# Tensor-engine layout turns in `turn` and `node_phase`: identity products replaced by the transpose instruction, and the wait ahead of the node output bank

A Trainium2 kernel in raw Bass, reviewed for correctness before it was run.

## The reference

~~~python
import numpy as np
import jax
import jax.numpy as jnp
def _softmax(x, axis=-1):
    return jax.nn.softmax(x, axis=axis)
def _gelu(x):
    return jax.nn.gelu(x, approximate=True)
def _silu(x):
    return jax.nn.silu(x)
def _sigmoid(x):
    return jax.nn.sigmoid(x)
def _layernorm(x, axis=-1, eps=1e-05):
    m = jnp.mean(x, axis=axis, keepdims=True)
    v = jnp.var(x, axis=axis, keepdims=True)
    return (x - m) / jnp.sqrt(v + eps)
def _scatter_add(tgt, idx, src, axis=0):
    return tgt.at[idx].add(src)
def _segment_sum(src, seg, n):
    return jax.ops.segment_sum(src, seg, n)
kernel_name = 'mk_gnn_resnorm_d4_gnn_r8_8b0f88'
def setup_inputs(seed: int=0):
    np.random.seed(seed)
    _w = jnp.asarray
    def _rec_inputs():
        import jax
        import jax.numpy as jnp
        _gk = jax.random.key(seed)
        x = -0.0005121 + 1.001 * jax.random.normal(jax.random.fold_in(_gk, 1), (12500, 32), jnp.float32)
        _s = jax.random.randint(jax.random.fold_in(_gk, 2), (100000,), 0, 12500, jnp.int32)
        _d = jax.random.randint(jax.random.fold_in(_gk, 3), (100000,), 0, 12500, jnp.int32)
        _loop = jnp.arange(12500, dtype=jnp.int32)
        src = jnp.concatenate([_s, _d, _loop])
        dst = jnp.concatenate([_d, _s, _loop])
        _o = jnp.argsort(dst, stable=True)
        src = src[_o]
        dst = dst[_o]
        edge_attr_3 = jax.random.uniform(jax.random.fold_in(_gk, 11), (212500, 3), jnp.float32, 0.0, 1)
        return (x, src, dst, edge_attr_3)
    x, src, dst, edge_attr_3 = _rec_inputs()
    def _L0_gnn_setup():
        import jax, jax.numpy as jnp
        import numpy as np
        N = 12500
        E = 200000
        IN_C, HID_C, OUT_C = (32, 64, 32)
        def _gin_conv(x, src, dst, W_a, b_a, W_b, b_b):
            agg = jax.ops.segment_sum(x[src], dst, num_segments=N)
            h = agg + x
            h = jax.nn.relu(h @ W_a + b_a)
            return h @ W_b + b_b
        key = jax.random.key(seed)
        ks = jax.random.split(key, 10)
        x = jax.random.normal(ks[0], (N, IN_C), dtype=jnp.float32)
        edge_index = jax.random.randint(ks[1], (2, E), 0, N, dtype=jnp.int64)
        def lin(k, fan_in, fan_out):
            kw, kb = jax.random.split(k)
            bound = 1.0 / np.sqrt(fan_in)
            W = jax.random.uniform(kw, (fan_in, fan_out), minval=-bound, maxval=bound, dtype=jnp.float32)
            b = jax.random.uniform(kb, (fan_out,), minval=-bound, maxval=bound, dtype=jnp.float32)
            return (W, b)
        W1, b1 = lin(ks[2], IN_C, HID_C)
        W2, b2 = lin(ks[3], HID_C, HID_C)
        W3, b3 = lin(ks[4], HID_C, HID_C)
        W4, b4 = lin(ks[5], HID_C, OUT_C)
        return {'x': x, 'edge_index': edge_index, 'W1': W1, 'b1': b1, 'W2': W2, 'b2': b2, 'W3': W3, 'b3': b3, 'W4': W4, 'b4': b4}
    _L0_gnn_all = _L0_gnn_setup()
    _L0_gnn_in = {k: v for k, v in _L0_gnn_all.items() if k in ('W1', 'b1', 'W2', 'b2', 'W3', 'b3', 'W4', 'b4')}
    del _L0_gnn_all
    def _L1_gnn_setup():
        import jax, jax.numpy as jnp
        import numpy as np
        K = 2
        N_NODES = 12500
        N_EDGES = 200000
        D_FEAT = 32
        key = jax.random.key(seed)
        k1, k2 = jax.random.split(key)
        x = jax.random.normal(k1, (N_NODES, D_FEAT), dtype=jnp.float32)
        edge_index = jax.random.randint(k2, (2, N_EDGES), 0, N_NODES, dtype=jnp.int32)
        return {'x': x, 'edge_index': edge_index}
    _L1_gnn_all = _L1_gnn_setup()
    _L1_gnn_in = {k: v for k, v in _L1_gnn_all.items() if k in ()}
    del _L1_gnn_all
    def _L2_gnn_setup():
        import jax, jax.numpy as jnp
        import numpy as np
        N = 6250
        E = 200000
        C = 32
        KS = 4
        DIM = 3
        K3 = KS ** DIM
        NEG = 0.01
        EPS = 1e-05
        _BITS = np.array([[s >> d & 1 for d in range(DIM)] for s in range(2 ** DIM)], dtype=np.int32)
        def _basis(edge_attr):
            v = edge_attr * (KS - 1)
            lo = jnp.floor(v)
            f = v - lo
            lo = lo.astype(jnp.int32)
            bits = jnp.asarray(_BITS)
            idx = jnp.clip(lo[:, None, :] + bits[None], 0, KS - 1)
            w = jnp.where(bits[None] == 1, f[:, None, :], 1.0 - f[:, None, :])
            basis = jnp.prod(w, axis=-1)
            wi = idx[..., 0] + KS * idx[..., 1] + KS * KS * idx[..., 2]
            return (basis, wi)
        def _sconv(x, src, dst, basis, wi, W, R, b):
            n = x.shape[0]
            z = jnp.einsum('nc,kco->nko', x, W)
            msg = jnp.zeros((src.shape[0], W.shape[2]), x.dtype)
            for s in range(basis.shape[1]):
                msg = msg + basis[:, s, None] * z[src, wi[:, s]]
            agg = jax.ops.segment_sum(msg, dst, num_segments=n)
            cnt = jax.ops.segment_sum(jnp.ones((dst.shape[0],), x.dtype), dst, num_segments=n)
            agg = agg / jnp.clip(cnt, 1.0)[:, None]
            return agg + x @ R + b
        def _bn(x, g, be):
            mu = x.mean(0)
            var = x.var(0)
            return (x - mu) * jax.lax.rsqrt(var + EPS) * g + be
        def _leaky(x):
            return jnp.where(x >= 0, x, NEG * x)
        key = jax.random.key(seed)
        ks = jax.random.split(key, 32)
        inp = {'patch_embs': jax.random.normal(ks[0], (N, C), jnp.float32), 'edge_index': jax.random.randint(ks[1], (2, E), 0, N, jnp.int32), 'edge_attr': jax.random.uniform(ks[2], (E, DIM), jnp.float32)}
        i = 3
        for l in (1, 2, 3):
            inp[f'W{l}'] = jax.random.normal(ks[i], (K3, C, C), jnp.float32) * 0.05
            i += 1
            inp[f'R{l}'] = jax.random.normal(ks[i], (C, C), jnp.float32) * 0.1
            i += 1
            inp[f'b{l}'] = jnp.zeros((C,), jnp.float32)
            inp[f'g{l}'] = jnp.ones((C,), jnp.float32)
            inp[f'be{l}'] = jnp.zeros((C,), jnp.float32)
        return inp
    _L2_gnn_all = _L2_gnn_setup()
    _L2_gnn_in = {k: v for k, v in _L2_gnn_all.items() if k in ('W1', 'R1', 'b1', 'g1', 'be1', 'W2', 'R2', 'b2', 'g2', 'be2', 'W3', 'R3', 'b3', 'g3', 'be3')}
    del _L2_gnn_all
    def _L3_gnn_setup():
        import jax, jax.numpy as jnp
        import numpy as np
        N_NODES = 6250
        DEG = 16
        N_HEAD = 4
        F_IN = 32
        F_OUT = 32
        key = jax.random.key(seed)
        k_h, k_w, k_fw, k_fb = jax.random.split(key, 4)
        h = jax.random.normal(k_h, (N_NODES, F_IN), dtype=jnp.float32)
        src = jnp.repeat(jnp.arange(N_NODES, dtype=jnp.int64), DEG)
        offs = (jnp.arange(DEG, dtype=jnp.int64) + 1) * 97
        dst = (src.reshape(N_NODES, DEG) + offs[None, :]).reshape(-1) % N_NODES
        edge_index = jnp.stack([src, dst], axis=0)
        gain = 1.414
        bound_w = gain * np.sqrt(6.0 / (F_IN + F_OUT))
        w = jax.random.uniform(k_w, (N_HEAD, F_IN, F_OUT), jnp.float32, -bound_w, bound_w)
        bound_fc = np.sqrt(1.0 / (2 * F_OUT))
        fc_w = jax.random.uniform(k_fw, (1, 2 * F_OUT), jnp.float32, -bound_fc, bound_fc)
        fc_b = jax.random.uniform(k_fb, (1,), jnp.float32, -bound_fc, bound_fc)
        bias = jnp.zeros((F_OUT,), jnp.float32)
        return {'h': h, 'edge_index': edge_index, 'w': w, 'fc_w': fc_w, 'fc_b': fc_b, 'bias': bias}
    _L3_gnn_all = _L3_gnn_setup()
    _L3_gnn_in = {k: v for k, v in _L3_gnn_all.items() if k in ('w', 'fc_w', 'fc_b', 'bias')}
    del _L3_gnn_all
    return {'x': x, 'src': src, 'dst': dst, 'edge_attr_3': edge_attr_3, 'L0_gnn_W1': _L0_gnn_in['W1'], 'L0_gnn_b1': _L0_gnn_in['b1'], 'L0_gnn_W2': _L0_gnn_in['W2'], 'L0_gnn_b2': _L0_gnn_in['b2'], 'L0_gnn_W3': _L0_gnn_in['W3'], 'L0_gnn_b3': _L0_gnn_in['b3'], 'L0_gnn_W4': _L0_gnn_in['W4'], 'L0_gnn_b4': _L0_gnn_in['b4'], 'L2_gnn_W1': _L2_gnn_in['W1'], 'L2_gnn_R1': _L2_gnn_in['R1'], 'L2_gnn_b1': _L2_gnn_in['b1'], 'L2_gnn_g1': _L2_gnn_in['g1'], 'L2_gnn_be1': _L2_gnn_in['be1'], 'L2_gnn_W2': _L2_gnn_in['W2'], 'L2_gnn_R2': _L2_gnn_in['R2'], 'L2_gnn_b2': _L2_gnn_in['b2'], 'L2_gnn_g2': _L2_gnn_in['g2'], 'L2_gnn_be2': _L2_gnn_in['be2'], 'L2_gnn_W3': _L2_gnn_in['W3'], 'L2_gnn_R3': _L2_gnn_in['R3'], 'L2_gnn_b3': _L2_gnn_in['b3'], 'L2_gnn_g3': _L2_gnn_in['g3'], 'L2_gnn_be3': _L2_gnn_in['be3'], 'L3_gnn_w': _L3_gnn_in['w'], 'L3_gnn_fc_w': _L3_gnn_in['fc_w'], 'L3_gnn_fc_b': _L3_gnn_in['fc_b'], 'L3_gnn_bias': _L3_gnn_in['bias']}
def reference(x, src, dst, edge_attr_3, L0_gnn_W1, L0_gnn_b1, L0_gnn_W2, L0_gnn_b2, L0_gnn_W3, L0_gnn_b3, L0_gnn_W4, L0_gnn_b4, L2_gnn_W1, L2_gnn_R1, L2_gnn_b1, L2_gnn_g1, L2_gnn_be1, L2_gnn_W2, L2_gnn_R2, L2_gnn_b2, L2_gnn_g2, L2_gnn_be2, L2_gnn_W3, L2_gnn_R3, L2_gnn_b3, L2_gnn_g3, L2_gnn_be3, L3_gnn_w, L3_gnn_fc_w, L3_gnn_fc_b, L3_gnn_bias):
    import jax
    import jax.numpy as jnp
    def _L0_gnn_ref(x, edge_index, W1, b1, W2, b2, W3, b3, W4, b4):
        import jax, jax.numpy as jnp
        import numpy as np
        N = 12500
        E = 200000
        IN_C, HID_C, OUT_C = (32, 64, 32)
        def _gin_conv(x, src, dst, W_a, b_a, W_b, b_b):
            agg = jax.ops.segment_sum(x[src], dst, num_segments=N)
            h = agg + x
            h = jax.nn.relu(h @ W_a + b_a)
            return h @ W_b + b_b
        src, dst = (edge_index[0], edge_index[1])
        h = jax.nn.relu(_gin_conv(x, src, dst, W1, b1, W2, b2))
        out = _gin_conv(h, src, dst, W3, b3, W4, b4)
        return out
    def _L1_gnn_ref(x, edge_index):
        import jax, jax.numpy as jnp
        import numpy as np
        K = 2
        N_NODES = 12500
        N_EDGES = 200000
        D_FEAT = 32
        n = x.shape[0]
        x = jax.nn.relu(x)
        loops = jnp.arange(n, dtype=edge_index.dtype)
        src = jnp.concatenate([edge_index[0], loops])
        dst = jnp.concatenate([edge_index[1], loops])
        deg = jax.ops.segment_sum(jnp.ones_like(src, dtype=x.dtype), dst, num_segments=n)
        dinv = jax.lax.rsqrt(jnp.maximum(deg, 1.0))
        norm = (dinv[src] * dinv[dst])[:, None]
        for _ in range(K):
            x = jax.ops.segment_sum(x[src] * norm, dst, num_segments=n)
        return x
    def _L2_gnn_ref(patch_embs, edge_index, edge_attr, W1, R1, b1, g1, be1, W2, R2, b2, g2, be2, W3, R3, b3, g3, be3):
        import jax, jax.numpy as jnp
        import numpy as np
        N = 6250
        E = 200000
        C = 32
        KS = 4
        DIM = 3
        K3 = KS ** DIM
        NEG = 0.01
        EPS = 1e-05
        _BITS = np.array([[s >> d & 1 for d in range(DIM)] for s in range(2 ** DIM)], dtype=np.int32)
        def _basis(edge_attr):
            v = edge_attr * (KS - 1)
            lo = jnp.floor(v)
            f = v - lo
            lo = lo.astype(jnp.int32)
            bits = jnp.asarray(_BITS)
            idx = jnp.clip(lo[:, None, :] + bits[None], 0, KS - 1)
            w = jnp.where(bits[None] == 1, f[:, None, :], 1.0 - f[:, None, :])
            basis = jnp.prod(w, axis=-1)
            wi = idx[..., 0] + KS * idx[..., 1] + KS * KS * idx[..., 2]
            return (basis, wi)
        def _sconv(x, src, dst, basis, wi, W, R, b):
            n = x.shape[0]
            z = jnp.einsum('nc,kco->nko', x, W)
            msg = jnp.zeros((src.shape[0], W.shape[2]), x.dtype)
            for s in range(basis.shape[1]):
                msg = msg + basis[:, s, None] * z[src, wi[:, s]]
            agg = jax.ops.segment_sum(msg, dst, num_segments=n)
            cnt = jax.ops.segment_sum(jnp.ones((dst.shape[0],), x.dtype), dst, num_segments=n)
            agg = agg / jnp.clip(cnt, 1.0)[:, None]
            return agg + x @ R + b
        def _bn(x, g, be):
            mu = x.mean(0)
            var = x.var(0)
            return (x - mu) * jax.lax.rsqrt(var + EPS) * g + be
        def _leaky(x):
            return jnp.where(x >= 0, x, NEG * x)
        src, dst = (edge_index[0], edge_index[1])
        basis, wi = _basis(edge_attr)
        x = _bn(_leaky(_sconv(patch_embs, src, dst, basis, wi, W1, R1, b1)) + patch_embs, g1, be1)
        x = _bn(_leaky(_sconv(x, src, dst, basis, wi, W2, R2, b2)) + x, g2, be2)
        x = _bn(_sconv(x, src, dst, basis, wi, W3, R3, b3) + x, g3, be3)
        return x
    def _L3_gnn_ref(h, edge_index, w, fc_w, fc_b, bias):
        import jax, jax.numpy as jnp
        import numpy as np
        N_NODES = 6250
        DEG = 16
        N_HEAD = 4
        F_IN = 32
        F_OUT = 32
        n_head, f_in, f_out = w.shape
        n = h.shape[0]
        src, dst = (edge_index[0], edge_index[1])
        hp = jnp.einsum('nf,hfo->hno', h, w)
        w_src = fc_w[0, :f_out]
        w_dst = fc_w[0, f_out:]
        a_src = jnp.einsum('hnf,f->hn', hp, w_src)
        a_dst = jnp.einsum('hnf,f->hn', hp, w_dst)
        e = a_src[:, src] + a_dst[:, dst] + fc_b[0]
        e = jax.nn.leaky_relu(e, negative_slope=0.2)
        seg_max = jax.ops.segment_max(e.T, src, num_segments=n)
        e = jnp.exp(e - seg_max.T[:, src])
        seg_sum = jax.ops.segment_sum(e.T, src, num_segments=n)
        att = e / seg_sum.T[:, src]
        msg = att[:, :, None] * hp[:, dst, :]
        agg = jax.vmap(lambda m: jax.ops.segment_sum(m, src, num_segments=n))(msg)
        out = agg.mean(axis=0) + bias
        return out
    edge_index = jnp.stack([src, dst])
    x = _layernorm(x + _L0_gnn_ref(x, edge_index, L0_gnn_W1, L0_gnn_b1, L0_gnn_W2, L0_gnn_b2, L0_gnn_W3, L0_gnn_b3, L0_gnn_W4, L0_gnn_b4), axis=-1)
    x = _layernorm(x + _L1_gnn_ref(x, edge_index), axis=-1)
    x = _layernorm(x + _L2_gnn_ref(x, edge_index, edge_attr_3, L2_gnn_W1, L2_gnn_R1, L2_gnn_b1, L2_gnn_g1, L2_gnn_be1, L2_gnn_W2, L2_gnn_R2, L2_gnn_b2, L2_gnn_g2, L2_gnn_be2, L2_gnn_W3, L2_gnn_R3, L2_gnn_b3, L2_gnn_g3, L2_gnn_be3), axis=-1)
    x = _layernorm(x + _L3_gnn_ref(x, edge_index, L3_gnn_w, L3_gnn_fc_w, L3_gnn_fc_b, L3_gnn_bias), axis=-1)
    return x
_drawn_inputs = setup_inputs
def setup_inputs(seed=0):
    import zlib
    import numpy as np
    out = dict(_drawn_inputs(seed))
    spreads = {'L2_gnn_b1': (0.0, 0.1),
     'L2_gnn_g1': (1.0, 0.2),
     'L2_gnn_be1': (0.0, 0.79),
     'L2_gnn_b2': (0.0, 0.299),
     'L2_gnn_g2': (1.0, 0.2),
     'L2_gnn_be2': (0.0, 0.8),
     'L2_gnn_b3': (0.0, 0.8),
     'L2_gnn_g3': (1.0, 0.2),
     'L2_gnn_be3': (0.0, 0.1),
     'L3_gnn_bias': (0.0, 0.1)}
    factors = {'L0_gnn_b3': 4.44, 'L2_gnn_W2': 3.702, 'L2_gnn_W3': 2.914}
    for name, (base, spread) in spreads.items():
        noise = np.random.default_rng([zlib.crc32(name.encode()), seed]).standard_normal(out[name].shape)
        drawn = base * np.exp(spread * noise) if base else spread * noise
        out[name] = jnp.asarray(drawn.astype(out[name].dtype))
    for name, factor in factors.items():
        out[name] = (out[name] * factor).astype(out[name].dtype)
    return out
~~~

## The kernel before

This version passed the check below.

Parts that the change does not touch are left out, as marked.

~~~python
from contextlib import ExitStack
import concourse.bass as bass
from concourse import mybir
F32 = mybir.dt.float32
I32 = mybir.dt.int32
ALU = mybir.AluOpType
ACT = mybir.ActivationFunctionType
AX = mybir.AxisListType
P = 128
N = 12500
C = 32
HID = 64
NT = -(-N // P)
NP = NT * P
LAST_ROWS = N - (NT - 1) * P
E = 212500
G = 16
TW = 16
GW = 144
SUB = 4
SUBS = G // SUB
ET = 1664
TURNS = ET // (2 * G)
WIN = P
BT = 7
BN = BT * P
QT = P // C
QUADS = (0, BT - QT)
BLOCKS = NT // BT
RCH = ET // P
KS = 4
K12 = KS * KS
BASIS = KS + K12
HEADS = 4
SCAL = 2 * HEADS
L3ROW = C + SCAL
BIG = 1.0e30
EPS = 1e-5
# ... lines 39 to 49 left out
def build(nc, x, src_tile, dst_tile, dst_base, half_base, src_row, dst_ext, attr_tile, gW1, gb1, gW2, gb2, gW3, gb3,
          gW4, gb4, sW, sR, sb_, sg, sbe, aw, fc_w, fc_b, abias, out):
    ctx = ExitStack()
    with ctx:
        def sb(name, shape, dt=F32):
            return ctx.enter_context(nc.sbuf_tensor(name, shape, dt))
        def sem(name):
            return ctx.enter_context(nc.semaphore(name))
        tab_h = nc.dram_tensor("tab_h", [NP, HID], F32).ap()
        tabs = {n: nc.dram_tensor(f"tab_{n}", [NP, C], F32).ap() for n in ("gcn1", "gcn2", "sp1", "sp2", "sp3")}
        tab_att = nc.dram_tensor("tab_att", [NP, L3ROW], F32).ap()
        basis_d = nc.dram_tensor("basis_d", [P, ET * BASIS], F32).ap()
        cnt_d = nc.dram_tensor("cnt_d", [NP], F32).ap()
        edge_rows = nc.dram_tensor("edge_rows", [P, ET * L3ROW], F32).ap()
        TABLE = {"gin1": x, "gin2": tab_h, "gcn1": tabs["gcn1"], "gcn2": tabs["gcn2"], "sp1": tabs["sp1"],
                 "sp2": tabs["sp2"], "sp3": tabs["sp3"], "collect": tab_att}
        ROW = {p: C for p in TABLE}
        ROW["gin2"], ROW["collect"] = HID, L3ROW
        PASSES = ["gin1", "gin2", "gcn1", "gcn2", "sp1", "sp2", "sp3", "collect", "apply"]
        SPLINE = ["sp1", "sp2", "sp3"]
# ... lines 70 to 172 left out
        ps = ctx.enter_context(nc.psum_tensor("ps", [P, 8, 512], F32))
# ... lines 174 to 191 left out
        ONLY = {p: {"pe": ([mom_ps, agg_ps], [sums_ready, ut_ps, z_ready]),
# ... lines 193 to 223 left out
        NODE = ["gin1", "gin2", "gcn1", "gcn2", "sp1", "sp2", "sp3", "apply"]
        HIDDEN = ["gin1", "gin2"]
# ... lines 226 to 228 left out
        out_ps = Signal(sem("out_ps"), {p: BLOCKS for p in NODE}, lead=2)
        out_done = Signal(sem("out_done"), {p: BLOCKS for p in NODE}, lead=2)
        fm_done = Signal(sem("fm_done"), {"gin1": BLOCKS}, lead=1)
        TURNED = ["x", "gin2", "gcn1", "sp1", "sp2", "sp3", "collect"]
        PROJ = ["sp1", "sp2", "sp3", "collect"]
# ... lines 234 to 245 left out
        LEADS = {"pe": [sums_ready, ut_ps, z_ready, mom_ps, agg_ps, out_ps, turned_ps, proj_ps, cturn_ps],
                 "dve": [added, u_ready, y_ready, v_ready, mom_added, agg_added, bas_ready, out_done, proj_done],
                 "act": [ut_ready, hid_ready, fm_done, turned, cturned, scal_copied]}
        def lead_in(eng, name):
            for s in LEADS[name]:
                eng.sem_inc(s.sem, s.lead)
        def two_ways(eng, name, p, close, wide):
            eng.wait_ge(far_known, 1)
            is_far = eng.value_load(far_i[0:1, 0:1], min_val=0, max_val=1)
            of_close, of_wide = ONLY[p].get(name, ([], []))
            with eng.If(is_far == 0):
                close(p)
# ... lines 258 to 266 left out
        def rows(p, h):
            w = {"gin1": C + 4, "apply": L3ROW}.get(p) or ROW[p]
            return gbuf[:, h, 0:G * w].rearrange("p (t c) -> p t c", c=w)
        def acc_rows(p):
            return {"gin1": C + 1, "gin2": HID, "apply": P}.get(p, C)
        def flat(bank, n, rows_=P):
            return ps[0:rows_, bank:bank + -(-n // 512), :].rearrange("p b n -> p (b n)")[:, 0:n]
        STORES = ["gin2", "gcn1", "gcn2", "sp1", "sp2", "sp3", "collect"]
        LOADS = [
            (w1[:, :], gW1), (w2[:, :], gW2), (w3[:, :], gW3), (w4[:, :], gW4),
            (b1c[:, :], gb1.unsqueeze(1)), (b2c[:, :], gb2.unsqueeze(1)), (b3c[:, :], gb3.unsqueeze(1)),
            (b2r[:, :], gb2.partition_broadcast(P)), (b4r[:, :], gb4.partition_broadcast(P)),
            (wh[:, :], aw.rearrange("h f o -> (h f) o")),
            (fcr[:, :, :].rearrange("p s o -> p (s o)"), fc_w.broadcast_to([P, 2 * C])),
            (fcb[:, :], fc_b.partition_broadcast(P)), (abr[:, :], abias.partition_broadcast(P)),
        ]
        for q in range(QT):
            LOADS.append((whf[q * C:(q + 1) * C, :, :], aw.rearrange("h f o -> f h o")))
        for l in range(3):
            for k0 in range(KS):
                LOADS.append((wk[k0 * C:(k0 + 1) * C, l, :, :], sW[l].rearrange("(k m) c o -> m c k o", m=KS)[k0]))
            for q in range(QT):
                LOADS.append((rw[q * C:(q + 1) * C, l, q * C:(q + 1) * C], sR[l]))
            for dst, v in ((sbr, sb_), (sgr, sg), (sber, sbe)):
# ... lines 291 to 293 left out
        def _(sp):
            sp.dma_start(xn[:, :, :], x.rearrange("(t p) c -> p t c", p=P)).then_inc(xload, 16)
            for dst, src in ((target.bitcast(I32), dst_tile), (first_target.bitcast(I32), dst_base.broadcast_to([P, ET])),
                             (base[:, :], dst_base)):
                sp.dma_start(dst, src).then_inc(xload, 16)
            def store_table(p):
                n = STORES.index(p) + 1
                src = {"gin2": tb_h, "gcn1": tb, "gcn2": tb, "collect": tb_att}.get(p, xc[:, :, :])
                sp.wait_ge(table_ready, n)
                sp.dma_start(TABLE[p].rearrange("(t p) c -> p t c", p=P), src).then_inc(stored, 16)
            def index_loads(p, close=False):
                with sp.Fori(0, TURNS) as i:
                    for h in range(2):
                        k, tile0 = 2 * i + h, (2 * i + h) * G
                        if p != "apply":
                            sp.wait_ge(gathered[p][h], i * (16 * G))
                            sp.dma_start(idx[:, h, :], src_tile[:, bass.ds(tile0, G)]).then_inc(idx_in[h], 16)
# ... lines 311 to 314 left out
                        if p in SPLINE:
                            if close:
                                sp.wait_ge(v_ready.sem, v_ready.done(p, G * (k - 2) + G - 1))
                            else:
                                sp.wait_ge(y_ready.sem, y_ready.done(p, 2 * SUBS * (k - 2) + 2 * SUBS - 1))
                            sp.dma_start(bs[:, h, :, :].rearrange("p t k -> p (t k)"),
                                         basis_d[:, bass.ds(tile0 * BASIS, G * BASIS)]).then_inc(basis_in[h], 16)
                        if p == "apply":
                            sp.wait_ge(u_ready.sem, u_ready.done(p, SUBS * (k - 2) + SUBS - 1))
                            sp.dma_start(gbuf[:, h, 0:G * L3ROW],
# ... lines 325 to 330 left out
            for p in PASSES[1:-1]:
# ... lines 332 to 335 left out
                if p in SPLINE:
                    two_ways(sp, "sp", p, lambda p: index_loads(p, close=True), index_loads)
                elif p == "collect":
                    for dst, src in ((t1, dst_ext[1:1 + P * ET]), (pen_f, dst_ext[0:P * ET]),
                                     (pen_b, dst_ext[2:2 + P * ET])):
                        sp.dma_start(dst.bitcast(I32), src.rearrange("(p e) -> p e", p=P)).then_inc(seg_in, 16)
                    sp.dma_start(pen_self.bitcast(I32), src_row).then_inc(seg_in, 16)
                    index_loads(p)
                else:
                    index_loads(p)
            sp.wait_ge(scal_copied.sem, scal_copied.done("collect", halves - 1))
# ... lines 347 to 351 left out
            sp.wait_ge(table_ready, len(STORES) + 1)
            index_loads("apply")
            sp.wait_ge(table_ready, len(STORES) + 2)
            full = NT - 1
# ... lines 356 to 359 left out
        def _(pool):
            pool.memset(rw[:, :, :], 0.0).then_inc(rw_clear, 1)
            pool.memset(ones[:, :], 1.0).then_inc(consts, 1)
            pool.memset(ident[:, :], 0.0).then_inc(consts, 1)
            pool.memset(real[:, :], 1.0).then_inc(consts, 1)
            pool.iota(iota_i[:, :], pattern=[[1, GW]], base=0, channel_multiplier=0).then_inc(consts, 1)
            pool.wait_ge(consts, 4)
            pool.affine_select(out=ident[:, :], in_=ident[:, :], compare_op=ALU.not_equal, fill=1.0, base=0,
                               pattern=[[-1, P]], channel_multiplier=1).then_inc(consts, 1)
            pool.affine_select(out=real[:, :], in_=real[:, :], compare_op=ALU.is_ge, fill=0.0,
                               base=LAST_ROWS - 1, pattern=[[0, 1]], channel_multiplier=-1).then_inc(consts, 1)
            def gathers(p):
                if p != "gin1":
                    hold(pool, "pool", stored, 16 * (STORES.index(p) + 1))
                else:
                    hold(pool, "pool", ones_set, 1)
                with pool.Fori(0, TURNS) as i:
                    for h in range(2):
# ... lines 378 to 380 left out
                        elif p == "collect":
                            hold(pool, "pool", scal_copied.sem, scal_copied.done(p, k - 2))
                            hold(pool, "pool", rows_out[h], 16 * i)
                        else:
                            hold(pool, "pool", sums_ready.sem, sums_ready.done(p, SUBS * (k - 2) + SUBS - 1))
                        hold(pool, "pool", idx_in[h], (i + 1) * 16 + 16 * TURNS * PASSES.index(p))
                        for t in range(G):
                            pool.indirect_dma_start(
                                out=rows(p, h)[:, t, 0:ROW[p]], out_offset=None, in_=TABLE[p],
                                in_offset=bass.IndirectOffsetOnAxis(ap=idx[:, h, t:t + 1], axis=0),
                            ).then_inc(gathered[p][h], 16)
# ... lines 392 to 405 left out
            pool.wait_ge(table_ready, len(STORES) + 1)
            two_ways(pool, "pool", "apply", weigh_rows, lambda p: None)
        @block.tensor
        def _(pe):
            lead_in(pe, "pe")
# ... lines 411 to 415 left out
            def window_sums(p, k, h, s, rhs_row):
                g = SUBS * k + s
                pe.wait_ge(added.sem, added.done(p, SUB * (g - 2) + SUB - 1))
                for q in range(SUB):
                    m = acc_rows(p)
                    last = nc.tensor.matmul(ps[0:m, 6 + s % 2, q * WIN:(q + 1) * WIN], rhs_row(q),
                                            oh[:, h, s * SUB + q, :], start=True, stop=True)
                last.then_inc(sums_ready.sem, 1)
            def turns_of_rows(p, k, s):
                g = SUBS * k + s
                hold(pe, "pe", u_ready.sem, u_ready.done(p, g))
                pe.wait_ge(ut_ready.sem, ut_ready.done(p, g - 2))
                for q in range(SUB):
                    last = nc.tensor.transpose(ps[:, s % 2, q * P:(q + 1) * P], u0[:, s % 2, q, :], ident[:, :])
                last.then_inc(ut_ps.sem, 1)
            def kernels_product(p, k, s, half):
                u = 2 * (SUBS * k + s) + half
                hold(pe, "pe", ut_ready.sem, ut_ready.done(p, SUBS * k + s))
                pe.wait_ge(y_ready.sem, y_ready.done(p, u - 2))
                for q in range(2):
                    last = nc.tensor.matmul(ps[:, 2 + 2 * half + q, :], ut[:, s % 2, 2 * half + q, :],
                                            wk[:, SPLINE.index(p), :, :].rearrange("p k c -> p (k c)"),
                                            start=True, stop=True)
                last.then_inc(z_ready.sem, 1)
            def message_sums(p, k, h, s):
                hold(pe, "pe", msg_ready.sem, msg_ready.done(p, 2 * (SUBS * k + s) + 1))
                window_sums(p, k, h, s, lambda q: msg[:, s % 2, q, :])
            def edge_pass(p):
                with pe.Fori(0, TURNS) as i:
                    for h in range(2):
                        k = 2 * i + h
                        hold(pe, "pe", onehot_ready.sem, onehot_ready.done(p, k))
                        if p in SPLINE:
# ... lines 449 to 457 left out
                            message_sums(p, k, h, SUBS - 1)
                        elif p == "apply":
                            for s in range(SUBS):
                                hold(pe, "pe", u_ready.sem, u_ready.done(p, SUBS * k + s))
                                window_sums(p, k, h, s, lambda q: u0[:, s % 2, q, :])
                        else:
                            hold(pe, "pe", gathered[p][h], (i + 1) * (16 * G))
                            for s in range(SUBS):
                                window_sums(p, k, h, s, lambda q: rows(p, h)[:, s * SUB + q, 0:acc_rows(p)])
            def moments(p):
                l = SPLINE.index(p)
                def times_kernels(k, h, part):
# ... lines 470 to 472 left out
                        hold(pe, "pe", agg_added.sem, agg_added.done(p, k - 2))
                    for kk in range(part * SUBS, (part + 1) * SUBS):
                        last = nc.tensor.matmul(ps[0:C, 4 + h, 0:GW], wk[:, l, kk, :], mom[:, 1 - h, kk, 0:GW],
                                                start=(kk == 0), stop=(kk == K12 - 1))
                    if part == K12 // SUBS - 1:
                        last.then_inc(agg_ps.sem, 1)
                with pe.Fori(0, TURNS) as i:
                    for h in range(2):
                        k = 2 * i + h
                        for t in range(G):
                            n, s = G * k + t, t // SUB
                            if t % SUB == 0:
                                hold(pe, "pe", u_ready.sem, u_ready.done(p, SUBS * k + s))
                            hold(pe, "pe", v_ready.sem, v_ready.done(p, n))
                            pe.wait_ge(mom_added.sem, mom_added.done(p, n - SUB))
                            nc.tensor.matmul(ps[:, t % SUB, 0:K12 * TW], u0[:, s % 2, t % SUB, :],
                                             vb[:, t % SUB, :, :].rearrange("p k j -> p (k j)"),
                                             start=True, stop=True).then_inc(mom_ps.sem, 1)
                            if t >= SUB and t % 2 == 1 and (t - SUB) // 2 < SUBS:
                                times_kernels(k, h, (t - SUB) // 2)
                for part in range(SUBS):
                    times_kernels(2 * TURNS, 0, part)
            def half_sums(p):
                with pe.Fori(0, TURNS) as i:
                    for h in range(2):
                        k = 2 * i + h
                        hold(pe, "pe", onehot_ready.sem, onehot_ready.done(p, k))
                        hold(pe, "pe", agg_added.sem, agg_added.done(p, k - 2))
                        for t in range(G):
                            s = t // SUB
                            if t % SUB == 0:
                                hold(pe, "pe", u_ready.sem, u_ready.done(p, SUBS * k + s))
                            last = nc.tensor.matmul(ps[:, 4 + h, 0:GW], uh[:, s, t % SUB, :], oh_half[:, h, t, :],
                                                    start=(t == 0), stop=(t == G - 1))
                            if t % SUB == SUB - 1:
                                last.then_inc(sums_ready.sem, 1)
            def turn(name):
                proj = {"sp1": rw[:, 0, :], "sp2": rw[:, 1, :], "sp3": rw[:, 2, :], "collect": v8[:, :]}.get(name)
                with pe.Fori(0, BLOCKS // 2) as i:
                    for h in range(2):
                        b = 2 * i + h
                        hold(pe, "pe", tstaged.sem, tstaged.done(name, b))
                        pe.wait_ge(turned.sem, turned.done(name, b - 2))
                        if proj is None:
                            for j in range(BT):
                                last = nc.tensor.matmul(flat(2 * h, BN, C)[:, j * P:(j + 1) * P], stn[:, h, j, :],
                                                        ident[:, :], start=True, stop=True)
                        else:
                            for q, j in enumerate(QUADS):
                                last = nc.tensor.matmul(ps[:, 2 * h, q * P:(q + 1) * P],
                                                        stn[:, h, j:j + QT, :].rearrange("p t c -> p (t c)"),
                                                        ident[:, :], start=True, stop=True)
                        last.then_inc(turned_ps.sem, 1)
                    if proj is not None:
                        for h in range(2):
                            b, w = 2 * i + h, proj.shape[-1] // QT
                            hold(pe, "pe", turned.sem, turned.done(name, b))
                            pe.wait_ge(proj_done.sem, proj_done.done(name, b - 2))
                            for q, j in enumerate(QUADS):
                                last = nc.tensor.matmul(ps[:, 4 + h, j * w:(j + QT) * w],
                                                        xt[:, h, q * P:(q + 1) * P], proj, start=True, stop=True)
                            last.then_inc(proj_ps.sem, 1)
            def node_phase(p):
                first, bank = {"gin1": (w1, 0), "gin2": (w3, 0)}.get(p), None
                second = {"gin1": w2[:, :], "gin2": w4[:, :], "apply": wh[:, :]}.get(p, ident[0:C, 0:C])
                w = second.shape[-1]
                m = {"gin1": HID, "gin2": HID, "apply": P}.get(p, C)
                with pe.Fori(0, BLOCKS // 2) as i:
                    if first is not None:
                        for h in range(2):
                            b = 2 * i + h
                            hold(pe, "pe", staged.sem, staged.done(p, b))
                            hold(pe, "pe", hid_ready.sem, hid_ready.done(p, b - 1))
                            kk = C if p == "gin1" else HID
                            for c0, c1 in ((0, 512), (512, BN)):
                                last = nc.tensor.matmul(flat(0, BN, HID)[:, c0:c1], first[0][:, :],
                                                        stg[0:kk, h, c0:c1], start=True, stop=True)
                            last.then_inc(hid_ps.sem, 1)
                    for h in range(2):
                        b = 2 * i + h
                        if first is not None:
                            hold(pe, "pe", hid_ready.sem, hid_ready.done(p, b))
                        else:
                            hold(pe, "pe", staged.sem, staged.done(p, b))
                        src = hid if first is not None else stg
                        pe.wait_ge(out_done.sem, out_done.done(p, b - 2))
                        if p == "gin1":
                            hold(pe, "pe", fm_done.sem, fm_done.done(p, b - 1))
                            for c0, c1 in ((0, 512), (512, BN)):
                                nc.tensor.matmul(flat(2, BN, HID)[:, c0:c1], w2[:, :], hid[0:HID, h, c0:c1],
                                                 start=True, stop=True)
                        for j in range(BT):
                            last = nc.tensor.matmul(ps[:, 4 + h, j * w:(j + 1) * w], src[0:m, h, j * P:(j + 1) * P],
                                                    second, start=True, stop=True)
                        last.then_inc(out_ps.sem, 1)
            def col_sums():
                answer(lambda: nc.tensor.matmul(ps[:, 7, 0:C], ones[:, :], colsum[:, :], start=True, stop=True))
            def chunk_turns(name, n):
                with pe.Fori(0, n // 2) as i:
                    for h in range(2):
                        c = 2 * i + h
                        hold(pe, "pe", cstaged.sem, cstaged.done(name, c))
                        pe.wait_ge(cturned.sem, cturned.done(name, c - 1))
                        for r in range(RCH):
                            last = nc.tensor.transpose(flat(0, ET)[:, r * P:(r + 1) * P],
                                                       cst[h][:, r * P:(r + 1) * P], ident[:, :])
                        last.then_inc(cturn_ps.sem, 1)
            pe.wait_ge(consts, 6)
            turn("x")
            answer(lambda: nc.tensor.transpose(ps[0:1, 7, 0:P], far[:, :], ident[:, :]))
            edge_pass("gin1")
            pe.wait_ge(loads, 16 * len(LOADS))
            node_phase("gin1")
            answer(lambda: nc.tensor.transpose(ps[:, 7, 0:NT], cnt_rows[:, :], ident[0:NT, 0:NT]))
            edge_pass("gin2")
            node_phase("gin2")
            turn("gin2")
            edge_pass("gcn1")
            node_phase("gcn1")
            turn("gcn1")
            edge_pass("gcn2")
            node_phase("gcn2")
            for p in SPLINE:
                turn(p)
                two_ways(pe, "pe", p, moments, edge_pass)
                node_phase(p)
                col_sums()
                col_sums()
            turn("collect")
            chunk_turns("rows", SCAL)
            for carry_in in (carry[:, 0:P], carry[:, 1:P + 1]) * 2:
                answer(lambda: nc.tensor.transpose(ps[0:SCAL, 5, 0:P], car[:, :], ident[:, :]))
                answer(lambda: nc.tensor.transpose(ps[0:SCAL, 5, P:2 * P], pen8[:, :], ident[:, :]))
                answer(lambda: nc.tensor.transpose(ps[:, 6, 0:SCAL], carry_in, ident[0:SCAL, 0:SCAL]))
            chunk_turns("tiles", HEADS)
            two_ways(pe, "pe", "apply", half_sums, edge_pass)
            node_phase("apply")
        @block.scalar
        def _(act):
# ... lines 612 to 617 left out
            def root(n):
                if n == C:
                    answer(lambda: nc.scalar.activation(stat2[:, :], stat[:, :], ACT.Sqrt, bias=epsc[:, :], scale=1.0 / C))
                else:
                    answer(lambda: nc.scalar.activation(mean[:, :], ps[:, 7, 0:C], ACT.Sqrt, bias=epsc[:, :], scale=1.0 / N))
            def turn(name):
                with act.Fori(0, BLOCKS // 2) as i:
                    for h in range(2):
                        b = 2 * i + h
                        hold(act, "act", turned_ps.sem, turned_ps.done(name, b))
                        if name in PROJ:
                            hold(act, "act", proj_ps.sem, proj_ps.done(name, b - 2))
                            dst, src = xt[:, h, 0:len(QUADS) * P], ps[:, 2 * h, 0:len(QUADS) * P]
                        else:
                            dst, src = acc[0:C, bass.ds(b * BN, BN)], flat(2 * h, BN, C)
                        nc.scalar.activation(dst, src, ACT.Copy).then_inc(turned.sem, 1)
            def hidden(p):
                bias = {"gin1": b1c, "gin2": b3c}[p]
                with act.Fori(0, BLOCKS // 2) as i:
                    for h in range(2):
                        b = 2 * i + h
                        hold(act, "act", hid_ps.sem, hid_ps.done(p, b))
                        hold(act, "act", out_ps.sem, out_ps.done(p, b - 2))
                        nc.scalar.activation(hid[0:HID, h, :], flat(0, BN, HID), ACT.Relu,
                                             bias=bias[:, :]).then_inc(hid_ready.sem, 1)
                    for h in range(2):
                        b = 2 * i + h
                        if p == "gin1":
                            hold(act, "act", cnt_out, 16)
                            hold(act, "act", out_ps.sem, out_ps.done(p, b))
                            nc.scalar.activation(acc[0:HID, bass.ds(b * BN, BN)], flat(2, BN, HID), ACT.Relu,
                                                 bias=b2c[:, :]).then_inc(fm_done.sem, 1)
            def store_basis():
# ... lines 651 to 685 left out
            def chunk_turns(name, n):
                with act.Fori(0, n // 2) as i:
                    for h in range(2):
                        c = 2 * i + h
                        hold(act, "act", cturn_ps.sem, cturn_ps.done(name, c))
                        src = flat(0, ET)
                        if name == "rows":
                            dst = big[:, bass.ds(c * ET, ET)]
                        else:
                            src = src.rearrange("p (r q) -> p r q", r=RCH)
                            dst = nodes[:, bass.ds(c * ET, ET)].rearrange("p (q r) -> p r q", r=RCH)
                        nc.scalar.activation(dst, src, ACT.Copy).then_inc(cturned.sem, 1)
            act.wait_ge(ones_set, 1)
            nc.scalar.activation(warm[:, :], gbuf[:, 0, C:C + 1], ACT.Copy)
            turn("x")
            act.wait_ge(rw_clear, 1)
            for dst, src in LOADS:
                act.dma_start(dst, src).then_inc(loads, 16)
            store_basis()
            act.wait_ge(loads, 16 * len(LOADS))
            hidden("gin1")
            hidden("gin2")
            root(C)
            answer(lambda: nc.scalar.activation(stat[:, :], dinv2[:, :], ACT.Sqrt))
            turn("gin2")
            turn("gcn1")
            root(C)
# ... lines 713 to 726 left out
        def _(dve):
# ... lines 728 to 758 left out
            def layer_norm():
                link(v.tensor_reduce(stat[:, :], yn, axis=AX.X, op=ALU.add))
                link(v.tensor_scalar(stat[:, :], stat[:, :], 1.0 / C, None, ALU.mult))
                link(v.tensor_tensor(yn, yn, over_features(stat[:, :]), ALU.subtract))
                link(v.tensor_tensor(sq, yn, yn, ALU.mult))
# ... lines 764 to 766 left out
            def batch_norm(l):
                last, cols = NT - 1, (lambda a: a.rearrange("p t c -> p c t"))
                link(v.tensor_scalar(yn[:, last, :], yn[:, last, :], real[:, :], None, ALU.mult))
                ask_pe(v.tensor_reduce(colsum[:, :], cols(yn), axis=AX.X, op=ALU.add))
                link(v.tensor_scalar(mean[:, :], ps[:, 7, 0:C], 1.0 / N, None, ALU.mult))
                link(v.tensor_tensor(yn, yn, over_tiles(mean[:, :]), ALU.subtract))
                link(v.tensor_scalar(yn[:, last, :], yn[:, last, :], real[:, :], None, ALU.mult))
                link(v.tensor_tensor(sq, yn, yn, ALU.mult))
                ask_pe(v.tensor_reduce(colsum[:, :], cols(sq), axis=AX.X, op=ALU.add))
                ask_act(v.tensor_scalar(stat[:, 0:1], epsc[:, :], 1.0, None, ALU.mult))
                link(v.reciprocal(rstd[:, :], mean[:, :]))
                link(v.tensor_tensor(rstd[:, :], rstd[:, :], sgr[:, l, :], ALU.mult))
                link(v.tensor_tensor(yn, yn, over_tiles(rstd[:, :]), ALU.mult))
                link(v.tensor_tensor(xc[:, :, :], yn, over_tiles(sber[:, l, :]), ALU.add))
            def turn(name):
                src = {"x": xn[:, :, :], "gin2": tb, "gcn1": tb, "collect": xn[:, :, :]}.get(name, xc[:, :, :])
                with dve.Fori(0, BLOCKS // 2) as i:
                    for h in range(2):
                        b = 2 * i + h
                        hold(dve, "dve", turned_ps.sem, turned_ps.done(name, b - 2))
                        v.tensor_copy(stn[:, h, :, :], src[:, bass.ds(b * BT, BT), :]).then_inc(tstaged.sem, 1)
                    if name in PROJ:
                        for h in range(2):
                            b = 2 * i + h
                            dve.wait_ge(proj_ps.sem, proj_ps.done(name, b))
                            if name == "collect":
                                got = ps[:, 4 + h, 0:BT * SCAL].rearrange("p (t c) -> p t c", c=SCAL)
                                ins = v.tensor_scalar(tb_att[:, bass.ds(b * BT, BT), C:L3ROW], got, 1.0, None, ALU.mult)
                            else:
                                got = ps[:, 4 + h, 0:BT * C].rearrange("p (t c) -> p t c", c=C)
                                bias = sbr[:, SPLINE.index(name), :].unsqueeze(1).broadcast_to([P, BT, C])
                                ins = v.tensor_tensor(rn[:, bass.ds(b * BT, BT), :], got, bias, ALU.add)
                            ins.then_inc(proj_done.sem, 1)
                if name in PROJ:
                    dve.wait_ge(proj_done.sem, proj_done.done(name, BLOCKS - 1))
                else:
                    dve.wait_ge(turned.sem, turned.done(name, BLOCKS - 1))
            def node_phase(p):
# ... lines 805 to 810 left out
                with dve.Fori(0, BLOCKS // 2) as i:
                    for h in range(2):
                        b = 2 * i + h
                        hold(dve, "dve", out_ps.sem, out_ps.done(p, b - 2))
                        v.tensor_copy(stg[0:kk, h, :], acc[0:kk, bass.ds(b * BN, BN)]).then_inc(staged.sem, 1)
                    for h in range(2):
                        b = 2 * i + h
                        tiles = bass.ds(b * BT, BT)
                        dve.wait_ge(out_ps.sem, out_ps.done(p, b))
                        w = HID if p == "gin1" else C
                        got = ps[:, 4 + h, 0:BT * w].rearrange("p (t c) -> p t c", c=w)
                        if p == "gin1":
                            ins = v.tensor_tensor(tb_h[:, tiles, :], got,
                                                  b2r[:, :].unsqueeze(1).broadcast_to([P, BT, HID]), ALU.add)
                        elif p == "gin2":
                            ins = v.tensor_tensor(yn[:, tiles, :], got, b4r[:, :].unsqueeze(1).broadcast_to([P, BT, C]), ALU.add)
                        elif p == "apply":
                            ins = v.scalar_tensor_tensor(yn[:, tiles, :], got, 1.0 / HEADS,
                                                         abr[:, :].unsqueeze(1).broadcast_to([P, BT, C]), ALU.mult, ALU.add)
                        else:
                            scale, dst = {"gcn1": (dinv2, tb), "gcn2": (dinv, yn)}.get(p, (rcnt, yn))
                            ins = v.tensor_tensor(dst[:, tiles, :], got, over_features(scale[:, tiles], BT), ALU.mult)
                        ins.then_inc(out_done.sem, 1)
                dve.wait_ge(out_done.sem, out_done.done(p, BLOCKS - 1))
            def make_basis(tl, i, h):
                hold(dve, "dve", attr_in[h], (i + 1) * 16)
# ... lines 837 to 863 left out
            def weight_rows(p, k, h, s, close=False):
                g, t0 = SUBS * k + s, s * SUB
                if p == "apply":
                    hold(dve, "dve", sums_ready.sem, sums_ready.done(p, g - 2))
                    wts = tilech[:, 0:HEADS, bass.ds(k * G + t0, SUB)].rearrange("p h t -> p t h")
                else:
                    if close:
                        hold(dve, "dve", mom_ps.sem, mom_ps.done(p, SUB * (g - 2) + SUB - 1))
                    else:
                        hold(dve, "dve", ut_ps.sem, ut_ps.done(p, g - 2))
                    wts = bs[:, h, t0:t0 + SUB, 0:KS]
# ... lines 875 to 926 left out
            def moments(p):
# ... lines 928 to 941 left out
                def add_moments(k, h, t, at_):
# ... lines 943 to 946 left out
                    got = ps[:, t % SUB, 0:K12 * TW].rearrange("p (k j) -> p k j", j=TW)
                    v.tensor_tensor(to, to, got, ALU.add).then_inc(mom_added.sem, 1)
                def add_aggregate(k, h):
                    first = dve.value_load(half_prev[0:1, bass.ds(k, 1)], min_val=0, max_val=N)
                    hold(dve, "dve", agg_ps.sem, agg_ps.done(p, k))
                    dve.wait_ge(agg_added.sem, agg_added.done(p, k - 1))
                    to = acc[0:C, bass.ds(first, GW)]
                    v.tensor_tensor(to, to, ps[0:C, 4 + h, 0:GW], ALU.add).then_inc(agg_added.sem, 1)
                def turn_(i, last):
                    for h in range(2):
                        k = 2 * i + h
# ... lines 958 to 988 left out
            def half_sums(p):
# ... lines 990 to 997 left out
                def add_half(k, h, first):
                    hold(dve, "dve", sums_ready.sem, sums_ready.done(p, SUBS * k + SUBS - 1))
                    dve.wait_ge(agg_added.sem, agg_added.done(p, k - 1))
                    to = acc[:, bass.ds(first, GW)]
                    v.tensor_tensor(to, to, ps[:, 4 + h, 0:GW], ALU.add).then_inc(agg_added.sem, 1)
                def near_one_hots(k, h):
                    hold(dve, "dve", sums_ready.sem, sums_ready.done(p, SUBS * (k - 2) + SUBS - 1))
                    v.tensor_tensor(oh_half[:, h, :, :], iota_f[:, :].unsqueeze(1).broadcast_to([P, G, GW]),
                                    xc_flat[:, bass.ds(k * G, G)].unsqueeze(2).broadcast_to([P, G, GW]),
                                    ALU.is_equal).then_inc(onehot_ready.sem, 1)
                def turn_(i, first=False, last=False):
                    dve.load(regs[0:2], half_prev[0:1, bass.ds(2 * i, 2)])
                    firsts = [dve.snap(r, min_val=0, max_val=N) for r in regs[0:2]]
# ... lines 1011 to 1022 left out
            def chunk_turns(name, n):
                with dve.Fori(0, n // 2) as i:
                    for h in range(2):
# ... lines 1026 to 1029 left out
                        else:
                            src = big[:, bass.ds(c * ET, ET)].rearrange("p (r q) -> p r q", r=RCH)
                        v.tensor_copy(cst[h].rearrange("p (r q) -> p r q", r=RCH), src).then_inc(cstaged.sem, 1)
                dve.wait_ge(cturned.sem, cturned.done(name, n - 1))
            def scan_rows(chans, op0, op1, penalty, neutral, backward):
# ... lines 1035 to 1178 left out
def kernel(x, src, dst, edge_attr_3, L0_gnn_W1, L0_gnn_b1, L0_gnn_W2, L0_gnn_b2, L0_gnn_W3, L0_gnn_b3, L0_gnn_W4,
# ... lines 1180 to 1209 left out
    ap = {k[3:]: nc.dram_tensor(k, a.shape, mybir.dt.from_np(a.dtype), kind="ExternalInput").ap() for k, a in arrays.items()}
    out = nc.dram_tensor("out", (N, C), F32, kind="ExternalOutput").ap()
# ... lines 1212 to 1218 left out
~~~

## The change

The layout turns in `turn` and in the passes of `node_phase` without a second weight matrix were written as ordinary fp32 products against `ident`. They become `nc.tensor.transpose` with the same operands and destinations, so the tensor engine moves values instead of multiplying them. `node_phase` now marks "no second weight" with `None` and keeps `matmul` for gin1, gin2 and apply. The wait that protects the output bank uses the `hold` helper, like the other waits in that loop.

~~~diff
--- before.py
+++ after.py
@@ -514,15 +514,15 @@
                         hold(pe, "pe", tstaged.sem, tstaged.done(name, b))
                         pe.wait_ge(turned.sem, turned.done(name, b - 2))
                         if proj is None:
                             for j in range(BT):
-                                last = nc.tensor.matmul(flat(2 * h, BN, C)[:, j * P:(j + 1) * P], stn[:, h, j, :],
-                                                        ident[:, :], start=True, stop=True)
+                                last = nc.tensor.transpose(flat(2 * h, BN, C)[:, j * P:(j + 1) * P],
+                                                           stn[:, h, j, :], ident[:, :])
                         else:
                             for q, j in enumerate(QUADS):
-                                last = nc.tensor.matmul(ps[:, 2 * h, q * P:(q + 1) * P],
-                                                        stn[:, h, j:j + QT, :].rearrange("p t c -> p (t c)"),
-                                                        ident[:, :], start=True, stop=True)
+                                last = nc.tensor.transpose(ps[:, 2 * h, q * P:(q + 1) * P],
+                                                           stn[:, h, j:j + QT, :].rearrange("p t c -> p (t c)"),
+                                                           ident[:, :])
                         last.then_inc(turned_ps.sem, 1)
                     if proj is not None:
                         for h in range(2):
                             b, w = 2 * i + h, proj.shape[-1] // QT
@@ -533,10 +533,10 @@
                                                         xt[:, h, q * P:(q + 1) * P], proj, start=True, stop=True)
                             last.then_inc(proj_ps.sem, 1)
             def node_phase(p):
                 first, bank = {"gin1": (w1, 0), "gin2": (w3, 0)}.get(p), None
-                second = {"gin1": w2[:, :], "gin2": w4[:, :], "apply": wh[:, :]}.get(p, ident[0:C, 0:C])
-                w = second.shape[-1]
+                second = {"gin1": w2[:, :], "gin2": w4[:, :], "apply": wh[:, :]}.get(p)
+                w = C if second is None else second.shape[-1]
                 m = {"gin1": HID, "gin2": HID, "apply": P}.get(p, C)
                 with pe.Fori(0, BLOCKS // 2) as i:
                     if first is not None:
                         for h in range(2):
@@ -554,17 +554,20 @@
                             hold(pe, "pe", hid_ready.sem, hid_ready.done(p, b))
                         else:
                             hold(pe, "pe", staged.sem, staged.done(p, b))
                         src = hid if first is not None else stg
-                        pe.wait_ge(out_done.sem, out_done.done(p, b - 2))
+                        hold(pe, "pe", out_done.sem, out_done.done(p, b - 2))
                         if p == "gin1":
                             hold(pe, "pe", fm_done.sem, fm_done.done(p, b - 1))
                             for c0, c1 in ((0, 512), (512, BN)):
                                 nc.tensor.matmul(flat(2, BN, HID)[:, c0:c1], w2[:, :], hid[0:HID, h, c0:c1],
                                                  start=True, stop=True)
                         for j in range(BT):
-                            last = nc.tensor.matmul(ps[:, 4 + h, j * w:(j + 1) * w], src[0:m, h, j * P:(j + 1) * P],
-                                                    second, start=True, stop=True)
+                            to, tile = ps[:, 4 + h, j * w:(j + 1) * w], src[0:m, h, j * P:(j + 1) * P]
+                            if second is None:
+                                last = nc.tensor.transpose(to, tile, ident[0:C, 0:C])
+                            else:
+                                last = nc.tensor.matmul(to, tile, second, start=True, stop=True)
                         last.then_inc(out_ps.sem, 1)
             def col_sums():
                 answer(lambda: nc.tensor.matmul(ps[:, 7, 0:C], ones[:, :], colsum[:, :], start=True, stop=True))
             def chunk_turns(name, n):
~~~

## The check

The check is the build for the chip, then a run in the instruction-level simulator with its race detector on. The run must end, and the outputs must be finite and agree with the reference within bounds. The ways it can end:

A. it passes
B. a data race: two accesses to the same memory (SBUF, PSUM or DRAM) that nothing orders, a PSUM bank conflict among them
C. a semaphore race: a wait that different increments can meet, or an increment or clear that is not ordered with a wait and can change what the wait sees
D. deadlock or hang: instructions wait on each other for ever, whether the build finds the cycle, the simulator stops, or the run times out
E. NaN or inf turns up in an output or on the way
F. wrong values: finite, but they differ from the reference by more than the check allows
G. a read of memory that was never written or still holds another tile's data, or an access out of bounds
H. the build refuses the kernel: no space, an operand or instruction that the hardware rules do not allow, or a check of the builder such as low-precision accumulation
I. the chip stops the program with an error

## The review, before the run

**Shapes in `turn`.** Without a projection, `stn[:, h, j, :]` is [128, 32], `ident[:, :]` is [128, 128] and the destination slice of `flat(2 * h, BN, C)` is [32, 128]. That fits `out = in.T @ identity`. With a projection, `stn[:, h, j:j + QT, :]` flattens to [128, 128] and lands in 128 columns of bank `2 * h`. `QUADS` is (0, 3), so the two transposes fill columns 0 to 255, and the scalar engine copies exactly `len(QUADS) * P` = 256. BN is 896, so the seven 128-column slices meet the bank edge at j = 4 and none crosses it.

**Shapes in `node_phase`.** For gcn1, gcn2 and sp1 to sp3, m = 32. The tile is [32, 128], the identity is `ident[0:C, 0:C]` and the output is [128, 32] at `j * w`. With w = C = 32, seven slices use 224 columns of bank 4 + h, as before. gin1 (w = 64, 448 columns), gin2 and apply still take the `matmul` branch with the same `second`.

**Legality.** Unchanged, passing code already transposes with few stationary columns (`far[:, :]` into `ps[0:1, 7, 0:P]`), with few partitions (`ident[0:SCAL, 0:SCAL]`) and into a `flat` view (`chunk_turns`). Input, identity and PSUM are fp32, so a transpose that writes its input dtype fits.

**Written-bits.** The Trainium skill's PSUM page says an ordinary fp32 matmul adds or overwrites according to these bits. The replaced products were all `start=True`, and nothing accumulates onto a turned region. Later matmuls in these banks that begin a group also set `start`. Several transposes side by side in one bank already occur in `turns_of_rows`.

**`stn` and banks 0 to 3.** DVE writes `stn` after `turned_ps` for b - 2. PE reads it after `hold(... tstaged.done(name, b))`. The bank is reused only after `pe.wait_ge(turned.sem, turned.done(name, b - 2))`. Each h still has one increment, on its last transpose, so `turned_ps` rises by 2 per trip and BLOCKS = 14 per pass, as before. Tensor instructions complete in order, so the last one covers its predecessors.

**`stg` and banks 4, 5.** DVE refills `stg[:, h]` after `out_ps.done(p, b - 2)`, and PE reads it after `staged.done(p, b)`. `out_ps` still gets one increment per block from either branch. DVE evacuates after `out_ps.done(p, b)` and increments `out_done`.

**`hold` for `out_done`: least trusted.** The body of `hold` is not shown. Elsewhere it guards true dependencies such as `staged`, `hid_ready` and `agg_added`, so it must wait at least as firmly as `wait_ge`. The threshold is the same expression. For b = 0 and 1 it refers to blocks -2 and -1, which `lead=2` covers.

The order is also nearly implied. In trip i, DVE stages 2i and 2i + 1 only after issuing the evacuations of trip i - 1. `staged(b)` therefore follows the read of block b - 2 in DVE's queue. For gin1 and gin2 the chain goes on through `hid_ps` and `hid_ready`. A weaker `hold` would risk a race mainly if the detector does not credit that order.

**Deadlock.** PE waits for evacuation of b - 2, which needs `out_ps(b - 2)`, already issued in the previous trip. No new wait and no cycle appears.

**Initialisation.** `ident` is complete before `pe.wait_ge(consts, 6)`: four increments plus two selects. The source regions are the ones the products read.

**Numerics.** A transpose moves the value. The product summed x·1 with zeros, so precision cannot get worse and a NaN spreads less. The orientation is the same as `lhsT.T @ I`.

Chances: A 0.83, B 0.05, C 0.02, D 0.02, E 0.01, F 0.03, G 0.01, H 0.03, I 0.00.

Forecast: A

## The result

The version passed the check.

## Which parts matter

Each of these was run through the same check:

- the change without its part at lines 518 to 524 (from `last = nc.tensor.matmul(flat(2 * h, BN, C)[:, j * P:(j + 1) * P], stn[`) of the kernel before: passed the check
- the change without its part at lines 558 to 558 (from `pe.wait_ge(out_done.sem, out_done.done(p, b - 2))`) of the kernel before: passed the check

## Why

The version passes, and so do both partial versions. One keeps the old products in `turn`. The other keeps `pe.wait_ge(out_done.sem, out_done.done(p, b - 2))`. Neither part is needed for the pass. No run puts back only the products of `node_phase`, but the kernel before the change passed with products in every place that the change touches.

**Node output banks.** Transposes and products alike write `ps[:, 4 + h, j * w:(j + 1) * w]`. Without a second matrix, `w = C if second is None else second.shape[-1]` gives 32, so seven slices fill columns 0 to 223 of one bank. Had the width become P, seven slices would need 896 columns and run past the 512 of the bank (not run).

PE writes a block after the wait on `out_done.done(p, b - 2)`, and DVE reads it after `dve.wait_ge(out_ps.sem, out_ps.done(p, b))`. The bank is picked by h, so b and b - 2 share it and b - 1 does not. For b = 0 and 1, `lead=2` covers the threshold.

The index in that wait matters. In PE's code the `out_done` wait stands before `last.then_inc(out_ps.sem, 1)`. In DVE's code the wait on `out_ps.done(p, b)` stands before `ins.then_inc(out_done.sem, 1)`. Had PE waited for `out_done.done(p, b)`, it would wait for DVE's read of a block it had not yet written, while DVE waited for that block: a deadlock (not run).

**Counts.** `last` is bound in whichever branch runs, and the increment stays outside the loop over j. `out_ps` therefore rises by one per block, 14 per pass (98 tiles in blocks of 7). With the increment inside that loop it would rise by seven per block, and DVE could read a bank still being filled (not run).

**Operands.** In `node_phase` the tile is [32, 128] and the identity is `ident[0:C, 0:C]`, so the output is [128, 32]. In `turn` the input always has 128 partitions and the identity is `ident[:, :]`. The input, the identity and PSUM are all fp32. Passing code already held transposes with few partitions and with few columns: `ident[0:SCAL, 0:SCAL]`, and `far[:, :]` into `ps[0:1, 7, 0:P]`. Exchanging the two identities would make the contraction sizes disagree (not run).

**Turn banks.** Without a projection, `flat(2 * h, BN, C)` covers banks 0 and 1 or banks 2 and 3. The 128-column slices meet the bank edge at j = 4, so none straddles it. With a projection the two turns fill columns 0 to 255, and ACT copies `len(QUADS) * P` = 256. Reuse waits on `pe.wait_ge(turned.sem, turned.done(name, b - 2))`, which the change leaves alone.

**Written-bits.** A transposed region is never a partial sum. Later accumulations in these banks open with a start flag, such as `start=(kk == 0)` or `start=(t == 0)`, so whatever the transposes leave in the bits does no harm.

**Not settled.** With the transposes of `node_phase` in place, both forms of the `out_done` wait pass. That does not show what `hold` does beyond or instead of `wait_ge`. No run removes the wait altogether, so whether `staged` and `hid_ready` alone would order the bank's reuse stays open. No run shows whether the change saves time.

## On a chip

The Trainium skill's PSUM page says that accesses by two engines to one bank and quadrant at the same time raise a collision error on the chip, and that colliding reads can return wrong data. The semaphore chains in the code are meant to prevent that, but no chip run is shown. Nothing shown tests the chip's fp32 transposes with these operand shapes.

## The review in hindsight

The forecast of A was right. It was decided by working through shapes and counts: 224 columns in the output bank, the matching identities, one increment per block in either branch, and earlier transposes of the same kinds in passing code.

One step was weaker than its wording. On `hold`, the review wrote "so it must wait at least as firmly as `wait_ge`". That was inferred from how the helper is used elsewhere, not from its body. The run with the old wait put back also passed, so the two runs show that the choice made no difference to this check. They do not show that the two forms wait alike.

The added argument that `staged(b)` follows DVE's read of block b - 2 was rightly kept as a fallback and called only "nearly implied". No run tests it by removing the wait.

## What to carry to other kernels

When an identity product becomes a transpose, check the partition count of the input against the identity, the dtype of the output, the total columns against the banks set aside for them, and that no single output crosses the edge of a bank of 512 fp32 values. Check too that nothing accumulates on the result and that later groups in the bank open with a start flag. When a loop body gains a branch, count that each path still makes the one increment its reader expects. When one form of wait replaces another, compare the threshold and its lead; two versions that both pass do not prove the two forms equal.
